# A change to a kernel

A Trainium2 kernel in raw Bass. Each change is traced through the code before it is run; then its result is given, and at the end why.

## The inputs

From the reference program:

~~~python
kernel_name = 'mk_conv_seq_d2_conv_nchw128_r2_251faa'
~~~

The reference program's inputs, by name, type and shape:

~~~text
x: float32 [8, 64, 64, 64]
L0_conv_k_td: float32 [9, 64, 64]
L0_conv_k_dt: float32 [9, 64, 64]
L0_conv_k_lr: float32 [9, 64, 64]
L0_conv_k_rl: float32 [9, 64, 64]
L1_conv_w_fc1: float32 [16, 64]
L1_conv_ln1_w: float32 [16]
L1_conv_ln1_b: float32 [16]
L1_conv_w_fc2: float32 [1600, 16]
L1_conv_ln2_w: float32 [64]
L1_conv_ln2_b: float32 [64]
L1_conv_w_expand: float32 [256, 64]
L1_conv_w_shrink: float32 [64, 256]
L1_conv_grn_gamma: float32 [256]
L1_conv_grn_beta: float32 [256]
~~~

## The kernel

This version passes the check below. Parts that the changes do not touch are left out, as marked.

~~~python
import math
from contextlib import ExitStack
import concourse.bass as bass
from concourse import mybir
F32 = mybir.dt.float32
F32R = mybir.dt.float32r
BF16 = mybir.dt.bfloat16
ALU = mybir.AluOpType
ACT = mybir.ActivationFunctionType
AX = mybir.AxisListType
P = 128
B, C, H, W = 8, 64, 64, 64
TAPS = 9
REACH = 2
OFFSETS = 2 * REACH + 1
WP, HP = W // 2, H // 2
PADDED = WP + 2 * REACH
LINE = B * WP
UNROLL = 12
ROWS_A_LOAD = 4
SLOTS = 4
STAGES = 3
LOADS = H // ROWS_A_LOAD
BG = B // 2
K = 5
KD = 3
CR, CE = C // 4, 4 * C
HALVES = CE // P
EPS = 1e-6
T_GROUP = P // CR
T_GROUPS = -(-K * K // T_GROUP)
UNITS = 2 * B
ROWS = HP // 2
UCOLS = ROWS * W
CROWS = ROWS // 2
COLS = CROWS * W
SUBS = 2
STAT_COLS = UCOLS // 4 // SUBS
XW, XJ = W + K - 1, HP + 2
PE_TAPS = [(1, s) for s in range(K)]
DVE_TAPS = [("cross", 0), ("cross", 1), ("cross", 3), ("cross", 4), ("up", 0), ("up", 4), ("down", 0), ("down", 4),
            ("down", 3), ("cross", 2)]
MIDDLE = [("down", 2), ("up", 2)]
SIDES = [("up", 1), ("down", 1), ("up", 3)]
ACT_TAPS = [MIDDLE + SIDES, MIDDLE[::-1] + SIDES]
def build(nc, x, k_td, k_dt, k_lr, k_rl, fc1, ln1_w, ln1_b, fc2, ln2_w, ln2_b,
          expand, shrink, gamma, beta, out):
    with ExitStack() as ctx:
        ctx.enter_context(nc.allow_non_contiguous_dma(reason="small parameters and rows of images"))
        psum = ctx.enter_context(nc.psum_tensor("psum", [P, 8, 512], F32))
        bank = [psum[:, i, :] for i in range(8)]
        def sb(name, shape, dt=F32):
            return ctx.enter_context(nc.sbuf_tensor(name, shape, dt))
        kept = dict(
            x=sb("x", [P, B, HP, W]),
            ident=sb("ident", [P, P]),
            ident_half=sb("ident_half", [P, C]),
            centre=sb("centre", [P, 2, C]),
            line_sum=sb("line_sum", [P, B, HP]),
# ... lines 60 to 66 left out
            shrink_t=sb("shrink_t", [P, HALVES, C]),
# ... lines 68 to 74 left out
def scans(nc, bank, kept, x, kernels, fc1, ln1_w, ln1_b, fc2, ln2_w, ln2_b,
# ... lines 76 to 80 left out
    with ExitStack() as ctx:
        def sb(name, shape, dt=F32):
            return ctx.enter_context(nc.sbuf_tensor(name, shape, dt))
        def sem(name):
            return ctx.enter_context(nc.semaphore(name))
# ... lines 86 to 120 left out
        N_PARAMS = 15
        counts = [H, H - 1, W, W - 1]
        first = [sum(counts[:s]) for s in range(4)]
        def line(s, r):
            image = by_w if s < 2 else by_h
            if isinstance(r, int):
                return image[:, :, r, :]
            return image[:, :, bass.ds(r, 1), :].rearrange("p b a i -> p b (a i)")
        def kept_line(s, r):
            if s < 3:
                return line(s, r)
            if isinstance(r, int):
                return kept["x"][:, :, :, r]
            return kept["x"][:, :, :, bass.ds(r, 1)].rearrange("p b j a -> p b (j a)")
        head = [n % UNROLL for n in counts]
        def run(engine, s, step):
            for k in range(head[s]):
                step(s, k, (first[s] + k) % SLOTS)
            with engine.Fori(0, counts[s] // UNROLL) as i:
                for u in range(UNROLL):
                    step(s, UNROLL * i + (head[s] + u), (first[s] + head[s] + u) % SLOTS)
        def row_of(s, k):
            return k if s % 2 == 0 else k * -1 + (counts[s] - 1)
        def line_of(s, k):
            return line(s, row_of(s, k))
        block = ctx.enter_context(nc.Block())
        @block.sync
        def _(sp):
            def load(n):
                for g in range(2):
                    sp.dma_start(
                        stage[C * g:C * g + C, n % STAGES, :, :, :].rearrange("c b h w -> c b (h w)"),
                        x[BG * g:BG * g + BG, :, ROWS_A_LOAD * n:ROWS_A_LOAD * (n + 1), :]
                        .rearrange("b c h w -> c b (h w)")).then_inc(x_loaded[n % STAGES], 16)
            def load_taps(s):
                k = kernels[s].rearrange("t i o -> i t o")
                for pi in range(2):
                    for po in range(2):
                        lo = pi - po
                        d0 = 1 if lo < 0 else 0
                        n = OFFSETS - abs(lo)
                        t0 = lo + 2 * d0
                        sp.dma_start(taps[C * pi:C * pi + C, s, d0:d0 + n, po, :],
                                     k[:, t0:t0 + 2 * n - 1:2, :]).then_inc(taps_loaded[s], 16)
# ... lines 165 to 174 left out
            for h in range(2):
# ... lines 176 to 181 left out
                sp.dma_start(ln2[C * h:C * h + C, 1:2],
                             ln2_b.rearrange("(c a) -> c a", a=1)).then_inc(params, 16)
            sp.dma_start(shrink_in[:, :], shrink).then_inc(params, 16)
            sp.dma_start(kept["gamma"][:, :], gamma.rearrange("(m o) -> o m", m=HALVES)).then_inc(params, 16)
            sp.dma_start(kept["beta"][:, :], beta.rearrange("(m o) -> o m", m=HALVES)).then_inc(params, 16)
# ... lines 187 to 209 left out
            def step(s, k, slot):
                n = first[s] + k
                x_line = line_of(s, k)
                pool.wait_ge(high_ready, n + 1)
                pool.tensor_tensor(rest[:, slot % 2, :].rearrange("p (b i) -> p b i", b=B), x_line,
                                   line_hi[:, (slot + 1) % SLOTS, :, REACH:REACH + WP].bitcast(F32),
                                   ALU.subtract).then_inc(rest_ready, 1)
            def add_line(n, last_line):
                pool.wait_ge(line_done, n)
                pool.wait_ge(summed, n - first[3])
                pool.tensor_tensor(line_sum, line_sum, last_line, ALU.add).then_inc(summed, 1)
            def step_and_sum(s, k, slot):
                step(s, k, slot)
                if not isinstance(k, int) or k > 0:
                    add_line(first[s] + k, kept_line(s, k * -1 + counts[s]))
# ... lines 225 to 232 left out
        def _(act):
            def spread(i, n, part):
                g, p, v = part // 2, part % 2, n % STAGES
                load = STAGES * i + n
                rows = (by_w[:, :, ROWS_A_LOAD * load:ROWS_A_LOAD * (load + 1), :] if isinstance(i, int) else
                        by_w[:, :, bass.ds(ROWS_A_LOAD * load, ROWS_A_LOAD), :])
                if part == 0:
                    act.wait_ge(x_loaded[v], 32 * i + 32 * (n // STAGES + 1))
                act.activation(
                    rows[C * p:C * p + C, BG * g:BG * g + BG, :, :].rearrange("c b h i -> c b (h i)"),
                    stage[C * g:C * g + C, v, :, :, :]
                    .rearrange("c b h (i p) -> c b (h i) p", p=2)[:, :, :, p],
                    ACT.Copy).then_inc(x_spread, 1)
            def turn(r, j, hp, count):
                if count is not None:
                    act.wait_ge(line_done, count)
                for p in range(2):
                    o = by_h[C * hp:C * hp + C, :, :, :].rearrange("c b (i p) j -> c b i p j", p=2)
                    if isinstance(j, int):
                        dst = o[:, :, :, p, j]
                    else:
                        dst = o[:, :, :, p, bass.ds(j, 1)].rearrange("c b i a -> c b (i a)")
                    src = (by_w[C * p:C * p + C, :, r, :] if isinstance(r, int) else
                           by_w[C * p:C * p + C, :, bass.ds(r, 1), :].rearrange("c b a i -> c b (a i)"))
                    act.activation(dst, src, ACT.Copy).then_inc(turned, 1)
            def split_taps(s):
                act.wait_ge(taps_loaded[s], 64)
                act.activation(taps_hi[:, s, :, :], taps[:, s, :, :, :].rearrange("p d o c -> p d (o c)"),
                               ACT.Copy).then_inc(later_high, 1)
# ... lines 262 to 273 left out
            def turn_line(i, u):
                turn(i * -UNROLL + (H - u), i * (-UNROLL // 2) + (H - u) // 2, (H - u) % 2,
                     first[1] + u - 1 + UNROLL * i)
# ... lines 277 to 303 left out
            def split_low(s):
                dve.tensor_tensor(taps_lo[:, s, :, :], taps[:, s, :, :, :].rearrange("p d o c -> p d (o c)"),
                                  taps_hi[:, s, :, :].bitcast(F32), ALU.subtract).then_inc(taps_ready, 1)
            def split_later(s):
                dve.wait_ge(later_high, s)
                split_low(s)
# ... lines 310 to 314 left out
            def prepare_constants():
                dve.wait_ge(consts, 1)
                dve.memset(kept["pick"][0:C, SUBS - 1:SUBS], 1.0 / C)
                dve.memset(kept["pick"][C:P, 2 * SUBS - 1:2 * SUBS], 1.0 / C)
                dve.wait_ge(ident_ready, 1)
                dve.tensor_tensor(kept["ident_half"][:, :], ident[:, 0:C], ident[:, C:P], ALU.add)
                dve.wait_ge(params, 16 * N_PARAMS)
                for hp in range(2):
                    half = slice(C * hp, C * hp + C)
                    dve.tensor_scalar(kept["centre"][half, hp, :], ident[half, half], 1.0 / C, ln2[half, 0:1],
                                      ALU.subtract, ALU.mult)
            part = slice(REACH, REACH + WP)
            as_lines = lambda t: t.rearrange("p (b i) -> p b i", b=B)
            def keep_line(s, k, slot):
                made = (slot + 1) % SLOTS
                dve.wait_ge(low_ready, first[s] + k + 1)
                dve.tensor_tensor(kept_line(s, row_of(s, k)), line_hi[:, made, :, part].bitcast(F32),
                                  line_lo[:, made, :, part].bitcast(F32), ALU.add).then_inc(line_done, 1)
            def high(s, k, slot):
                n = first[s] + k
                x_line = line_of(s, k)
                dve.lower_ap(x_line)
                if not isinstance(n, int) or n >= SLOTS:
                    dve.wait_ge(line_done, n - SLOTS + 1)
                dve.wait_ge(main_done, n + 1)
                dve.scalar_tensor_tensor(out=line_hi[:, (slot + 1) % SLOTS, :, part],
                                         in0=as_lines(line_ps[slot][:, 0:LINE]), scalar=0.0,
                                         in1=x_line, op0=ALU.max, op1=ALU.add).then_inc(high_ready, 1)
            def low(s, k, slot):
                n = first[s] + k
                dve.wait_ge(rest_ready, n + 1)
                dve.wait_ge(low_done, n + 1)
                dve.scalar_tensor_tensor(out=line_lo[:, (slot + 1) % SLOTS, :, part],
                                         in0=as_lines(line_ps[slot][:, 0:LINE]), scalar=0.0,
                                         in1=as_lines(rest[:, slot % 2, :]), op0=ALU.max,
                                         op1=ALU.add).then_inc(low_ready, 1)
            def low_then_high(s, k, slot):
                low(s, k, slot)
                high(s, k + 2, (slot + 2) % SLOTS)
                keep_line(s, k, slot)
# ... lines 355 to 380 left out
        def _(pe):
            def main_product(s, k, slot):
                n = first[s] + k
                if not isinstance(n, int) or n > 0:
                    pe.wait_ge(high_ready, n)
                for d in range(OFFSETS):
                    mm = pe.matmul(line_ps[slot][:, 0:LINE], taps_hi[:, s, d, :],
                                   line_hi[:, slot, :, d:d + WP], start=(d == 0), stop=(d == OFFSETS - 1))
                mm.then_inc(main_done, 1)
            def low_products(s, k, slot):
                n = first[s] + k
# ... lines 392 to 397 left out
                for d in range(OFFSETS):
                    mm = pe.matmul(line_ps[slot][:, 0:LINE], taps_hi[:, s, d, :],
                                   line_lo[:, slot, :, d:d + WP], start=False, stop=(d == OFFSETS - 1),
                                   skip_group_check=True)
                mm.then_inc(low_done, 1)
            def step(s, k, slot):
                main_product(s, k + 1, (slot + 1) % SLOTS)
                low_products(s, k, slot)
            def scan(s):
                main_product(s, 0, first[s] % SLOTS)
                for k in range(head[s] - 1):
                    step(s, k, (first[s] + k) % SLOTS)
                with pe.Fori(0, counts[s] // UNROLL) as i:
                    for u in range(UNROLL):
                        step(s, UNROLL * i + (head[s] - 1 + u), (first[s] + head[s] - 1 + u) % SLOTS)
                pe.wait_ge(high_ready, first[s] + counts[s])
                low_products(s, counts[s] - 1, (first[s] + counts[s] - 1) % SLOTS)
            def prepare():
# ... lines 416 to 424 left out
                for g in range(T_GROUPS):
                    n = min(P, K * K * CR - g * P)
                    mm = pe.transpose(prep_ps[2][0:n, g * P:(g + 1) * P], fc2_in[:, g * P:g * P + n], ident[:, :])
                mm.then_inc(prep_mm, 1)
            pe.wait_ge(line_zero, 1)
            pe.wait_ge(taps_ready, 1)
# ... lines 431 to 439 left out
def block_two(nc, psum, kept, out):
    x = kept["x"]
    conv_ps, exp_ps, out_ps, stat_ps = psum[:, 0:4, :], psum[:, 4:6, :], psum[:, 6, :], psum[:, 7, :]
    acc = conv_ps.rearrange("p (u c) (j w) -> p u (c j) w", u=2, w=W)
    with ExitStack() as ctx:
        def sb(name, shape, dt=F32):
            return ctx.enter_context(nc.sbuf_tensor(name, shape, dt))
        def sem(name):
            return ctx.enter_context(nc.semaphore(name))
        N_DVE, N_ACT = len(DVE_TAPS) + 1, len(ACT_TAPS[0])
        PART_STEPS = N_ACT - 1
        VAR_STEPS = 2
        WIDE = 3
        INNERS = 2
        EXP_SETS = 2
        LAST = UNITS - 1
        FREE_CONV = 4 * (LAST - 1)
        RESP_STEPS = 5
        x_hi = sb("x_hi", [P, 2, ROWS, XW], F32R)
        x_lo = sb("x_lo", [P, 2, ROWS, XW], F32R)
        dyn_hi = sb("dyn_hi", [P, 2, len(PE_TAPS), 2, C], F32R)
        dyn_lo = sb("dyn_lo", [P, 2, len(PE_TAPS), 2, C], F32R)
        crossed = sb("crossed", [P, 2, ROWS, W])
        prod = sb("prod", [P, PART_STEPS, ROWS, W])
        part = sb("part", [P, 2, ROWS, W])
        spread = part[:, 0, :, :].rearrange("p j w -> p (j w)").rearrange("p (g k c) -> p g k c", k=SUBS, c=P)
        last_wide = prod[:, :, :, :].rearrange("p (m h) j w -> p m h (j w)", m=HALVES)
        inner = sb("inner", [P, INNERS, ROWS, W])
        squares = sb("squares", [P, UCOLS])
        mean_sq = sb("mean_sq", [P, STAT_COLS])
        var = sb("var", [P, STAT_COLS])
        std = sb("std", [P, STAT_COLS])
        rstd = sb("rstd", [P, 2, STAT_COLS])
        rstd_wide = sb("rstd_wide", [P, UCOLS])
        normed = sb("normed", [P, UCOLS])
        dump = sb("dump", [P, 2 * UCOLS], BF16)
        wide = sb("wide", [P, HALVES, 2, WIDE, UCOLS])
        energy = sb("energy", [P, HALVES, 3])
        resp = sb("resp", [P, 6, HALVES])
        shrink_now = sb("shrink_now", [P, HALVES, C])
        expand_w = sb("expand_w", [P, HALVES, P])
# ... lines 481 to 493 left out
        rstd_dram = nc.dram_tensor("rstd_dram", [2, P, STAT_COLS], F32, kind="Internal").ap()
# ... lines 495 to 518 left out
        var_step = sem("var_step")
        std_ready = sem("std_ready")
# ... lines 521 to 525 left out
        normed_ready = sem("normed_ready")
# ... lines 527 to 531 left out
        resp_step = sem("resp_step")
        resp_mean = sem("resp_mean")
        out_done = sem("out_done")
        finished = sem("finished")
        stored = sem("stored")
        SLOTS_RUN = range(-1, UNITS)
        def place(u, kind, col):
            b, h = u // 2, u % 2
            dw = col - 2
            w0, w1 = max(0, -dw), min(W, W - dw)
            j0, j1 = ROWS * h, ROWS * (h + 1)
            if kind == "up":
                lo = max(j0, 1)
                return (x[:, b, lo - 1:j1 - 1, w0 + dw:w1 + dw], slice(lo - j0, ROWS), slice(w0, w1),
                        tap_all[:, col, b:b + 1])
            if kind == "down":
                hi = min(j1, HP - 1)
                return (x[:, b, j0 + 1:hi + 1, w0 + dw:w1 + dw], slice(0, hi - j0), slice(w0, w1),
                        tap_all[:, (K - 1) * K + col, b:b + 1])
            return crossed[:, h, :, w0 + dw:w1 + dw], slice(0, ROWS), slice(w0, w1), tap_cross[:, col, b:b + 1]
        def exp_set(e):
            first = 4 if e < FREE_CONV else (4, 0)[(e - FREE_CONV) % EXP_SETS]
            return psum[:, first:first + 2, :]
        def out_bank(k):
            if k < 2 * (LAST - 3):
                return out_ps
            return psum[:, (6, 7, 6, 7, 4, 5, 0, 1)[k - 2 * (LAST - 3)], :]
        gamma_ps = stat_ps[:, 2 * STAT_COLS + 4:2 * STAT_COLS + 4 + HALVES]
        factor_ps = stat_ps[:, 2 * STAT_COLS + 8:2 * STAT_COLS + 8 + HALVES]
        def grown(u):
            return wide[:, :, :, u % WIDE, :] if u < LAST else last_wide
        def resp_col(b):
            return stat_ps[:, 2 * STAT_COLS:2 * STAT_COLS + 1] if b < B - 1 else psum[:, 3, 0:1]
        block = ctx.enter_context(nc.Block())
        @block.sync
        def _(sp):
            o = out.rearrange("b c (j p) w -> b p c j w", p=2)
            def cross(u):
                b, h = u // 2, u % 2
                if u >= 2:
                    sp.wait_ge(tap_step, N_DVE * (u - 1))
                lo, hi = max(ROWS * h - 1, 0), min(ROWS * (h + 1) + 1, HP)
                sp.dma_start(crossed[0:C, h, ROWS - (ROWS * (h + 1) - 1 - lo):ROWS, :],
                             x[C:P, b, lo:ROWS * (h + 1) - 1, :]).then_inc(crossed_loaded[h], 16)
                sp.dma_start(crossed[C:P, h, 0:hi - ROWS * h - 1, :],
                             x[0:C, b, ROWS * h + 1:hi, :]).then_inc(crossed_loaded[h], 16)
            def store(u):
                b, j = u // 2, ROWS * (u % 2)
                sp.wait_ge(finished, 2 * (u + 1))
                for p in range(2):
                    sp.dma_start(o[b, p][:, j:j + ROWS, :], x[C * p:C * p + C, b, j:j + ROWS, :]).then_inc(stored, 16)
            def store_chunk(u, c):
                b, j = u // 2, ROWS * (u % 2) + CROWS * c
                sp.wait_ge(finished, 2 * u + c + 1)
                for p in range(2):
                    sp.dma_start(o[b, p][:, j:j + CROWS, :], x[C * p:C * p + C, b, j:j + CROWS, :]).then_inc(stored, 16)
            def spread_rstd(u):
# ... lines 589 to 593 left out
                if u > 0:
                    sp.wait_ge(normed_ready, u)
                rows = rstd_dram[u % 2].rearrange("(g q) n -> g (q n)", g=4)
                for h in range(2):
# ... lines 598 to 610 left out
            for u in range(LAST - 1, UNITS):
                for c in range(2):
                    store_chunk(u, c)
            sp.wait_ge(stored, 32 * (UNITS + 2))
        @block.gpsimd
        def _(pool):
# ... lines 617 to 620 left out
            def split_high(u):
                pool.wait_ge(conv_done, 2 * (u - 1))
                pool.tensor_copy(x_hi[:, u % 2, :, 2:2 + W],
                                 x[:, u // 2, ROWS * (u % 2):ROWS * (u % 2 + 1), :]).then_inc(xhi_ready, 1)
            def split_low(u):
                pool.wait_ge(xhi_ready, u + 1)
                pool.tensor_tensor(x_lo[:, u % 2, :, 2:2 + W], x[:, u // 2, ROWS * (u % 2):ROWS * (u % 2 + 1), :],
                                   x_hi[:, u % 2, :, 2:2 + W].bitcast(F32), ALU.subtract).then_inc(xlo_ready, 1)
            def add_part(u, rows, cols, other):
                dst = part[:, u % 2, rows, cols]
                pool.tensor_tensor(dst, dst, other, ALU.add).then_inc(part_step, 1)
            def add_product(u, n):
                _, rows, cols, _ = place(u, *ACT_TAPS[u % 2][n])
                pool.wait_ge(prod_ready, N_ACT * u + n + 1)
                if u + n > 1:
                    pool.wait_ge(part_step, PART_STEPS * u + n - 1)
                add_part(u, rows, cols, prod[:, n - 1, rows, cols])
            def make_dyn(b):
                shape = [P, 2 * len(PE_TAPS), C]
                diagonal = kept["ident_half"][:, :].rearrange("p (a c) -> p a c", a=1).to_broadcast(shape)
                if b >= 2:
                    pool.wait_ge(conv_done, 4 * (b - 1))
                for t, full in ((tap_hi, dyn_hi), (tap_lo, dyn_lo)):
                    t = t[:, b, :, :].bitcast(F32).rearrange("p t (o a) -> p (t o) a", a=1).to_broadcast(shape)
                    last = pool.tensor_tensor(full[:, b % 2, :, :, :].rearrange("p t o c -> p (t o) c"),
                                              diagonal, t, ALU.mult)
                last.then_inc(dyn_ready, 1)
            def norm(u):
                pool.wait_ge(rstd_spread, 32 * (u + 1))
                if u > 0:
                    pool.wait_ge(exp_done, 4 * u)
                image = inner[:, u % INNERS, :, :].rearrange("p j w -> p (j w)")
                pool.tensor_tensor(normed[:, :], image, rstd_wide[:, :], ALU.mult).then_inc(normed_ready, 1)
            pool.wait_ge(taps_known, 1)
            pool.wait_ge(dyn_ready, 1)
            def make_spread():
                pool.wait_ge(tap_step, N_DVE * LAST)
                for k in range(SUBS):
                    row = kept["ident"][:, :].rearrange("p (g h k a) -> p g h k a", g=4, k=SUBS, a=1)[:, :, 0:2, k, :]
                    pool.tensor_copy(spread[:, :, k, :].rearrange("p g (h c) -> p g h c", c=C),
                                     row.to_broadcast([P, 4, 2, C])).then_inc(spread_made, 1)
            for s in range(UNITS):
                e = s - 2
                if e >= 0:
                    norm(e)
                for n in range(1, N_ACT):
                    add_product(s, n)
                if s + 2 < UNITS:
                    split_high(s + 2)
                    split_low(s + 2)
# ... lines 671 to 675 left out
        def _(act):
            def split_high(u):
                act.activation(x_hi[:, u % 2, :, 2:2 + W], x[:, u // 2, ROWS * (u % 2):ROWS * (u % 2 + 1), :],
                               ACT.Copy).then_inc(xhi_ready, 1)
            def product(u, n):
                src, rows, cols, weight = place(u, *ACT_TAPS[u % 2][n])
                if n == 0:
                    if u > 1:
                        act.wait_ge(tap_step, N_DVE * (u - 1))
                    dst = part[:, u % 2, rows, cols]
                else:
                    if u >= 1:
                        act.wait_ge(part_step, PART_STEPS * (u - 1) + n)
                    dst = prod[:, n - 1, rows, cols]
                act.activation(dst, src, ACT.Copy, scale=weight).then_inc(prod_ready, 1)
            def square(u):
                act.wait_ge(tap_step, N_DVE * (u + 1))
                if u > 0:
                    act.wait_ge(stats_done, u)
                act.activation(squares[:, :], inner[:, u % INNERS, :, :].rearrange("p j w -> p (j w)"),
                               ACT.Square).then_inc(squared, 1)
            def square_mean(u):
                act.wait_ge(stats_done, u + 1)
                act.activation(mean_sq[:, :], stat_ps[:, 0:STAT_COLS], ACT.Square).then_inc(mean_squared, 1)
            def root(u):
                act.wait_ge(var_step, VAR_STEPS * (u + 1))
                if u > 0:
                    act.wait_ge(rstd_ready, u)
                act.activation(std[:, :], var[:, :], ACT.Sqrt, bias=eps_col[:, :]).then_inc(std_ready, 1)
            def root_energy(b):
                act.wait_ge(energy_summed, b + 1)
                if b > 0:
                    act.wait_ge(resp_step, RESP_STEPS * b)
                act.activation(resp[:, 1, :], resp[:, 0, :], ACT.Sqrt).then_inc(resp_root, 1)
            def gelu(u, m, c):
                act.wait_ge(exp_done, 4 * u + 2 * m + c + 1)
                if m == 0 and WIDE <= u < LAST:
                    act.wait_ge(out_done, 2 * (u - WIDE) + c + 1)
                act.activation(grown(u)[:, m, :, c * COLS:(c + 1) * COLS], exp_set(4 * u + 2 * m + c),
                               ACT.Gelu, bias=expand_bias[:, m:m + 1]).then_inc(gelu_done, 1)
            def add_squares(u, m):
                b, h = u // 2, u % 2
                act.wait_ge(gelu_done, 4 * u + 2 * (m + 1))
                if h == 0 and b > 0:
                    act.wait_ge(energy_summed, b)
                if u + m > 0:
                    act.wait_ge(energy_ready, 2 * u + m)
                act.activation(dump[:, :].rearrange("p (a n) -> p a n", a=2),
                               grown(u)[:, m, :, :], ACT.Square,
                               accum_out=energy[:, m, h:h + 1]).then_inc(energy_ready, 1)
# ... lines 726 to 771 left out
        def _(dve):
            n_chain = [0]
            def link(ins):
                n_chain[0] += 1
                ins.then_inc(chain, 1)
                dve.wait_ge(chain, n_chain[0])
            def split_low(u):
                dve.wait_ge(xhi_ready, u + 1)
                dve.tensor_tensor(x_lo[:, u, :, 2:2 + W], x[:, 0, ROWS * u:ROWS * (u + 1), :],
                                  x_hi[:, u, :, 2:2 + W].bitcast(F32), ALU.subtract).then_inc(xlo_first, 1)
            def make_dyn():
                shape = [P, 2 * len(PE_TAPS), C]
                diagonal = kept["ident_half"][:, :].rearrange("p (a c) -> p a c", a=1).to_broadcast(shape)
                for t, full, ready in ((tap_hi, dyn_hi, dyn_first), (tap_lo, dyn_lo, dyn_ready)):
                    t = t[:, 0, :, :].bitcast(F32).rearrange("p t (o a) -> p (t o) a", a=1).to_broadcast(shape)
                    dve.tensor_tensor(full[:, 0, :, :, :].rearrange("p t o c -> p (t o) c"),
                                      diagonal, t, ALU.mult).then_inc(ready, 1)
            def add_part(u):
                dve.wait_ge(part_step, PART_STEPS * (u + 1))
                dve.wait_ge(tap_step, N_DVE * u + N_DVE - 1)
                if u >= INNERS:
                    dve.wait_ge(normed_ready, u - INNERS + 1)
                dve.scalar_tensor_tensor(out=inner[:, u % INNERS, :, :], in0=part[:, u % 2, :, :], scalar=1.0,
                                         in1=acc[:, u % 2, :, :], op0=ALU.mult, op1=ALU.add).then_inc(tap_step, 1)
            def take_tap(u, i):
                if i == N_DVE - 1:
                    return add_part(u) if u > 0 else add_first_part()
                src, rows, cols, weight = place(u, *DVE_TAPS[i])
                if i == 0:
                    dve.wait_ge(conv_done, 1 if u == 0 else 2 * (u + 1))
                    dve.wait_ge(crossed_loaded[u % 2], 32 * (u // 2 + 1))
                else:
# ... lines 804 to 809 left out
            def second_chunk():
                dve.wait_ge(crossed_loaded[0], 32)
                src, rows, cols, weight = place(0, *DVE_TAPS[-1])
                first_acc = out_ps.rearrange("p (j w) -> p j w", w=W)
                link(dve.tensor_scalar(first_acc[:, 0:rows.stop - CROWS, cols], src[:, CROWS - rows.start:rows.stop - rows.start, :],
                                       weight, None, ALU.mult))
                for i in range(N_DVE - 2):
                    src, rows, cols, weight = place(0, *DVE_TAPS[i])
                    here = first_acc[:, 0:rows.stop - CROWS, cols]
                    ins = dve.scalar_tensor_tensor(out=here, in0=src[:, CROWS - rows.start:rows.stop - rows.start, :],
                                                   scalar=weight, in1=here, op0=ALU.mult, op1=ALU.add)
                    link(ins)
            def add_first_part():
                dve.wait_ge(part_step, PART_STEPS)
                dve.wait_ge(conv_done, 2)
                dve.wait_ge(tap_step, N_DVE - 1)
                second = inner[:, 0, CROWS:ROWS, :]
                link(dve.scalar_tensor_tensor(out=second, in0=part[:, 0, CROWS:ROWS, :], scalar=1.0,
                                              in1=out_ps.rearrange("p (j w) -> p j w", w=W), op0=ALU.mult, op1=ALU.add))
                link(dve.scalar_tensor_tensor(out=second, in0=second, scalar=1.0, in1=acc[:, 0, CROWS:ROWS, :],
                                              op0=ALU.mult, op1=ALU.add))
                dve.scalar_tensor_tensor(out=inner[:, 0, 0:CROWS, :], in0=part[:, 0, 0:CROWS, :], scalar=1.0,
                                         in1=acc[:, 0, 0:CROWS, :], op0=ALU.mult, op1=ALU.add).then_inc(tap_step, 1)
            def make_var(u):
                dve.wait_ge(mean_squared, u + 1)
                if u > 0:
                    dve.wait_ge(std_ready, u)
                squares_mean = stat_ps[:, STAT_COLS:2 * STAT_COLS]
                dve.tensor_tensor(var[:, :], squares_mean, mean_sq[:, :], ALU.subtract).then_inc(var_step, 1)
                dve.wait_ge(var_step, VAR_STEPS * u + 1)
                dve.scalar_tensor_tensor(out=var[:, :], in0=var[:, :], scalar=0.0, in1=squares_mean, op0=ALU.max,
                                         op1=ALU.min).then_inc(var_step, 1)
            def make_rstd(u):
                dve.wait_ge(std_ready, u + 1)
                if u > 1:
                    dve.wait_ge(rstd_stored[u % 2], 16 * (u // 2))
                dve.reciprocal(rstd[:, u % 2, :], std[:, :]).then_inc(rstd_ready, 1)
            def norm(c):
                dve.wait_ge(wide_done, c + 1)
                dve.tensor_tensor(squares[:, c * COLS:(c + 1) * COLS],
                                  inner[:, LAST % INNERS, c * CROWS:(c + 1) * CROWS, :].rearrange("p j w -> p (j w)"),
                                  psum[:, 2 + c, :], ALU.mult).then_inc(normed_ready, 1)
            def add_squares(u, m):
                dve.wait_ge(gelu_done, 4 * u + 2 * (m + 1))
                dve.wait_ge(energy_ready, 2 * u + m)
                dve.wait_ge(energy_summed, u // 2)
                image = grown(u)[:, m, :, :]
                dve.tensor_tensor_reduce(dump[:, :].rearrange("p (a n) -> p a n", a=2), image, image, 1.0, 0.0,
                                         ALU.mult, ALU.add, energy[:, m, u % 2:u % 2 + 1]).then_inc(energy_ready, 1)
            def add_squares_chunk(c):
                dve.wait_ge(gelu_done, 4 * LAST + 3 + c)
                dve.wait_ge(energy_ready, 2 * LAST + 1 + c)
                image = grown(LAST)[:, 1, :, c * COLS:(c + 1) * COLS]
                dve.tensor_tensor_reduce(dump[:, 0:2 * COLS].rearrange("p (a n) -> p a n", a=2), image, image, 1.0, 0.0,
                                         ALU.mult, ALU.add, energy[:, 1, 1 + c:2 + c]).then_inc(energy_ready, 1)
            def sum_energy(b):
                dve.wait_ge(energy_ready, 4 * (b + 1) + (b == B - 1))
                dve.tensor_reduce(resp[:, 0, :], energy[:, :, :], AX.X, ALU.add).then_inc(energy_summed, 1)
            def respond(b):
                n = RESP_STEPS * b
                dve.wait_ge(resp_mean, b + 1)
                dve.tensor_scalar(resp[:, 2, 0:1], resp_col(b), EPS, None, ALU.add).then_inc(resp_step, 1)
                dve.wait_ge(resp_step, n + 1)
                dve.reciprocal(resp[:, 3, 0:1], resp[:, 2, 0:1]).then_inc(resp_step, 1)
                dve.wait_ge(resp_step, n + 2)
                gamma, factor = (gamma_ps, factor_ps) if b < B - 1 else (kept["gamma"][:, :], resp[:, 5, :])
                dve.scalar_tensor_tensor(out=resp[:, 4, :], in0=resp[:, 1, :], scalar=resp[:, 3, 0:1],
                                         in1=gamma, op0=ALU.mult, op1=ALU.mult).then_inc(resp_step, 1)
                dve.wait_ge(resp_step, n + 3)
                dve.tensor_scalar(factor, resp[:, 4, :], 1.0, None, ALU.add).then_inc(resp_step, 1)
                dve.wait_ge(resp_step, n + 4)
                shape = [P, HALVES, C]
                dve.tensor_tensor(shrink_now[:, :, :], kept["shrink_t"][:, :, :],
                                  factor.rearrange("p (m a) -> p m a", a=1).to_broadcast(shape),
                                  ALU.mult).then_inc(resp_step, 1)
            def finish(u, c):
                k = 2 * u + c
                b, j = u // 2, ROWS * (u % 2) + CROWS * c
                dve.wait_ge(out_done, k + 1)
                here = x[:, b, j:j + CROWS, :].rearrange("p j w -> p (j w)")
                dve.scalar_tensor_tensor(out=here, in0=out_bank(k), scalar=out_bias[:, :], in1=here,
                                         op0=ALU.add, op1=ALU.add).then_inc(finished, 1)
            dve.memset(energy[:, :, 2:3], 0.0)
            dve.tensor_reduce(pooled[:, :], kept["line_sum"][:, :, :], AX.X, ALU.add).then_inc(pooled_ready, 1)
            dve.memset(crossed[0:C, 0, 0, :], 0.0)
            dve.tensor_copy(gamma_ps, kept["gamma"][:, :])
            link(dve.memset(crossed[C:P, 1, ROWS - 1, :], 0.0))
            dve.wait_ge(pool_mm, 1)
            link(dve.tensor_reduce(hid_stat[:, 0:1], out_ps[0:B, 0:CR], AX.X, ALU.add))
            link(dve.tensor_scalar(hid_stat[:, 0:1], hid_stat[:, 0:1], 1.0 / CR, None, ALU.mult))
            link(dve.tensor_scalar(hid[:, 0, :], out_ps[0:B, 0:CR], hid_stat[:, 0:1], None, ALU.subtract))
            dve.tensor_tensor_reduce(hid[:, 1, :], hid[:, 0, :], hid[:, 0, :], 1.0, 0.0, ALU.mult, ALU.add,
                                     hid_stat[:, 1:2]).then_inc(hid_var, 1)
            dve.wait_ge(hid_sd, 1)
# ... lines 904 to 911 left out
            dve.tensor_tensor(hid_own[:, :, :],
                              out_ps[:, 2 * CR:2 * CR + B].rearrange("p (a b) -> p a b", a=1).to_broadcast(shape),
                              kept["own_t"][:, :].rearrange("p (t a) -> p t a", a=1).to_broadcast(shape),
                              ALU.mult).then_inc(own_ready, 1)
            split_low(0)
            split_low(1)
# ... lines 918 to 933 left out
            for s in SLOTS_RUN:
                w, n, v = s - 1, s - 3, s - 5
                taken = [0]
                def take(n):
                    if s in range(UNITS):
                        for i in range(taken[0], min(taken[0] + n, N_DVE)):
                            take_tap(s, i)
                    taken[0] += n
                take(2)
                if v >= 0:
                    finish(v, 0)
                take(2)
                if n in range(UNITS) and n % 2 == 1:
                    sum_energy(n // 2)
                if w in range(UNITS):
                    make_var(w)
                take(1)
                if w in range(UNITS):
                    make_rstd(w)
                take(1)
                if v >= 0:
                    finish(v, 1)
                take(1)
                if n in range(UNITS) and n % 2 == 1:
                    respond(n // 2)
                take(N_DVE)
            add_squares(LAST - 2, 1)
            sum_energy(B - 2)
            make_var(LAST)
            finish(LAST - 4, 0)
            make_rstd(LAST)
            finish(LAST - 4, 1)
            respond(B - 2)
            norm(0)
            norm(1)
            add_squares(LAST - 1, 1)
            finish(LAST - 3, 0)
            add_squares(LAST, 0)
            add_squares_chunk(0)
            add_squares_chunk(1)
            sum_energy(B - 1)
            finish(LAST - 3, 1)
            respond(B - 1)
            for u in (LAST - 2, LAST - 1, LAST):
                for c in range(2):
                    finish(u, c)
        @block.tensor
        def _(pe):
            pe.wait_ge(pooled_ready, 1)
            pe.matmul(out_ps[0:B, 0:CR], pooled[:, :], kept["fc1_t"][:, :], start=True, stop=True).then_inc(pool_mm, 1)
            def fold_weights():
                for m in range(HALVES):
                    pe.matmul(exp_ps[:, 0, m * P:(m + 1) * P], kept["centre"][:, :, :].rearrange("p o c -> p (o c)"),
                              kept["expand_t"][:, m, :], start=True, stop=True)
                for m in range(HALVES):
                    pe.matmul(exp_ps[:, 1, m:m + 1], kept["expand_t"][0:C, m, :], kept["ln2"][0:C, 1:2], start=True, stop=True)
                for hp in range(2):
                    for m in range(HALVES):
                        mm = pe.matmul(exp_ps[C * hp:C * hp + C, 1, HALVES:HALVES + 1], kept["shrink_t"][:, m, :],
                                       kept["beta"][:, m:m + 1], start=(m == 0), stop=(m == HALVES - 1))
                mm.then_inc(weights_mm, 1)
            pe.wait_ge(hid_ready, 1)
            pe.matmul(out_ps[:, 2 * CR:2 * CR + B],
# ... lines 997 to 999 left out
            for g in range(T_GROUPS):
                n = min(T_GROUP, K * K - T_GROUP * g)
                mm = pe.matmul(stat_ps[:, g * T_GROUP * B:(g * T_GROUP + n) * B], kept["fc2_t"][0:n * CR, g, :],
                               hid_own[0:n * CR, 0:n, :].rearrange("k t b -> k (t b)"), start=True, stop=True)
            mm.then_inc(pool_mm, 1)
            fold_weights()
            PIECES = 3
            def convolve(u, piece):
# ... lines 1008 to 1030 left out
                if piece == PIECES - 1:
                    mm.then_inc(conv_done, 1)
            def statistics(u):
                pe.wait_ge(squared, u + 1)
                if u > 0:
                    pe.wait_ge(var_step, VAR_STEPS * u)
                flat = inner[:, u % INNERS, :, :].rearrange("p j w -> p (j w)")
                for n, image in enumerate((flat, squares)):
                    for k in range(SUBS):
                        for g in range(4):
                            at = (g * SUBS + k) * STAT_COLS
                            mm = pe.matmul(stat_ps[32 * g:32 * g + 32, n * STAT_COLS:(n + 1) * STAT_COLS],
                                           kept["pick"][:, SUBS - 1 - k:SUBS - 1 - k + 32],
                                           image[:, at:at + STAT_COLS], start=(k == 0), stop=(k == SUBS - 1))
                mm.then_inc(stats_done, 1)
            def widen(c):
                if c == 0:
                    pe.wait_ge(rstd_ready, UNITS)
                    pe.wait_ge(spread_made, SUBS)
                    pe.wait_ge(tap_step, N_DVE * UNITS)
                for g in range(2):
                    for k in range(SUBS):
                        at = (g * SUBS + k) * STAT_COLS
                        mm = pe.matmul(psum[:, 2 + c, at:at + STAT_COLS], spread[:, 2 * c + g, k, :], rstd[:, LAST % 2, :],
                                       start=True, stop=True)
                mm.then_inc(wide_done, 1)
            def expand(u, m, c):
                e = 4 * u + 2 * m + c
                if e == 0:
                    pe.wait_ge(weights_ready, 1)
                if m == 0 and (c == 0 or u == LAST):
                    pe.wait_ge(normed_ready, u + 1 + c)
                if e == FREE_CONV + 1:
                    pe.wait_ge(tap_step, N_DVE * LAST)
                if 0 < e <= FREE_CONV:
                    pe.wait_ge(gelu_done, e)
                elif e >= FREE_CONV + EXP_SETS:
                    pe.wait_ge(gelu_done, e - EXP_SETS + 1)
                for hp in range(2):
                    half = slice(C * hp, C * hp + C)
                    image = normed if u < LAST else squares
                    mm = pe.matmul(exp_set(e)[:, hp, :], expand_w[half, m, :], image[half, c * COLS:(c + 1) * COLS],
                                   start=True, stop=True)
                mm.then_inc(exp_done, 1)
            def respond(b):
                pe.wait_ge(resp_root, b + 1)
                if b > 0:
                    pe.wait_ge(resp_step, RESP_STEPS * b)
                for m in range(HALVES):
                    mm = pe.matmul(resp_col(b), kept["mean_ce"][:, :].to_broadcast([P, P]), resp[:, 1, m:m + 1],
                                   start=(m == 0), stop=(m == HALVES - 1))
                mm.then_inc(resp_mean, 1)
            def shrink(u, c):
                k = 2 * u + c
                b, q = k // 4, k % 4
                if q == 0:
                    pe.wait_ge(resp_step, RESP_STEPS * (b + 1))
                elif k < 2 * (LAST - 3) + 1:
                    pe.wait_ge(finished, k)
                elif k < 4 * (B - 1):
                    pe.wait_ge(finished, k - 1)
                for m in range(HALVES):
                    for hp in range(2):
                        mm = pe.matmul(out_bank(k)[C * hp:C * hp + C, :], shrink_now[:, m, :],
                                       grown(u)[:, m, hp, c * COLS:(c + 1) * COLS],
                                       start=(m == 0), stop=(m == HALVES - 1))
                mm.then_inc(out_done, 1)
            for s in SLOTS_RUN:
                u, w, e, n, v = s + 1, s - 1, s - 2, s - 3, s - 5
                def conv(piece):
                    if u < UNITS:
                        convolve(u, piece)
                def at_e(m, c):
                    if e in range(UNITS):
                        expand(e, m, c)
                def at_v(c):
                    if v >= 0:
                        shrink(v, c)
                at_v(0)
                conv(0)
                conv(1)
                if w in range(UNITS):
                    statistics(w)
                at_e(0, 0)
# ... lines 1115 to 1117 left out
                conv(3)
                if n in range(UNITS) and n % 2 == 1:
                    respond(n // 2)
                at_e(1, 0)
                conv(4)
                conv(5)
                at_e(1, 1)
            shrink(LAST - 4, 0)
            statistics(LAST)
            expand(LAST - 1, 0, 0)
            expand(LAST - 1, 0, 1)
            shrink(LAST - 4, 1)
            respond(B - 2)
            widen(0)
            widen(1)
            expand(LAST - 1, 1, 0)
            expand(LAST - 1, 1, 1)
            expand(LAST, 0, 0)
            expand(LAST, 0, 1)
            shrink(LAST - 3, 0)
            expand(LAST, 1, 0)
            expand(LAST, 1, 1)
            shrink(LAST - 3, 1)
            shrink(LAST - 2, 0)
            shrink(LAST - 2, 1)
            respond(B - 1)
            for u in (LAST - 1, LAST):
                for c in range(2):
                    shrink(u, c)
_INS = ['x', 'L0_conv_k_td', 'L0_conv_k_dt', 'L0_conv_k_lr', 'L0_conv_k_rl', 'L1_conv_w_fc1', 'L1_conv_ln1_w',
        'L1_conv_ln1_b', 'L1_conv_w_fc2', 'L1_conv_ln2_w', 'L1_conv_ln2_b', 'L1_conv_w_expand',
        'L1_conv_w_shrink', 'L1_conv_grn_gamma', 'L1_conv_grn_beta']
_OUT = ((8, 64, 64, 64), 'float32')
def kernel(**inputs):
    import numpy as _np
    import concourse.bacc as _bacc
    from concourse import mybir as _mybir
    from concourse.bass_utils import run_bass_kernel_spmd as _run
    nc = _bacc.Bacc("TRN2", target_bir_lowering=False, num_devices=1)
    arrays, args = {}, []
    for name in _INS:
        a = _np.ascontiguousarray(inputs[name])
        arrays[f"in_{name}_dram"] = a
        args.append(nc.dram_tensor(f"in_{name}_dram", a.shape, _mybir.dt.from_np(a.dtype), kind="ExternalInput").ap())
    shape, dtype = _OUT
    args.append(nc.dram_tensor("out_0_dram", shape, _mybir.dt.from_np(_np.dtype(dtype)), kind="ExternalOutput").ap())
# ... lines 1164 to 1167 left out
~~~

## The check

Each version is built for the chip and then run in the instruction-level simulator with its race detector on. The run must end, and the outputs must be finite and agree with the reference within bounds. A version can fail by a data race, a semaphore race, a deadlock, NaN or inf, wrong values, a read of memory that it has not written, or a refusal by the build. The simulator fills memory that was never written with NaN and refuses most reads of bytes that still belong to an earlier tile.

## Change 1, to the kernel above

~~~diff
--- before.py
+++ after.py
@@ -453,7 +453,7 @@
         INNERS = 2
         EXP_SETS = 2
         LAST = UNITS - 1
-        FREE_CONV = 4 * (LAST - 1)
+        FREE_CONV = 4 * (LAST - 2)
         RESP_STEPS = 5
         x_hi = sb("x_hi", [P, 2, ROWS, XW], F32R)
         x_lo = sb("x_lo", [P, 2, ROWS, XW], F32R)
@@ -555,11 +555,15 @@
         def out_bank(k):
             if k < 2 * (LAST - 3):
                 return out_ps
-            return psum[:, (6, 7, 6, 7, 4, 5, 0, 1)[k - 2 * (LAST - 3)], :]
+            return psum[:, (6, 7, 2, 6, 4, 5, 0, 1)[k - 2 * (LAST - 3)], :]
         gamma_ps = stat_ps[:, 2 * STAT_COLS + 4:2 * STAT_COLS + 4 + HALVES]
         factor_ps = stat_ps[:, 2 * STAT_COLS + 8:2 * STAT_COLS + 8 + HALVES]
         def grown(u):
             return wide[:, :, :, u % WIDE, :] if u < LAST else last_wide
+        last_shrink = var[:, :].rearrange("p (m c) -> p m c", m=HALVES)
+        late_normed = crossed[:, 0, :, :].rearrange("p j w -> p (j w)")
+        def normed_of(u):
+            return normed[:, :] if u < LAST - 1 else late_normed if u == LAST - 1 else squares[:, :]
         def resp_col(b):
             return stat_ps[:, 2 * STAT_COLS:2 * STAT_COLS + 1] if b < B - 1 else psum[:, 3, 0:1]
         block = ctx.enter_context(nc.Block())
@@ -647,10 +651,10 @@
                 last.then_inc(dyn_ready, 1)
             def norm(u):
                 pool.wait_ge(rstd_spread, 32 * (u + 1))
-                if u > 0:
+                if 0 < u < LAST - 1:
                     pool.wait_ge(exp_done, 4 * u)
                 image = inner[:, u % INNERS, :, :].rearrange("p j w -> p (j w)")
-                pool.tensor_tensor(normed[:, :], image, rstd_wide[:, :], ALU.mult).then_inc(normed_ready, 1)
+                pool.tensor_tensor(normed_of(u), image, rstd_wide[:, :], ALU.mult).then_inc(normed_ready, 1)
             pool.wait_ge(taps_known, 1)
             pool.wait_ge(dyn_ready, 1)
             def make_spread():
@@ -879,7 +883,7 @@
                 dve.tensor_scalar(factor, resp[:, 4, :], 1.0, None, ALU.add).then_inc(resp_step, 1)
                 dve.wait_ge(resp_step, n + 4)
                 shape = [P, HALVES, C]
-                dve.tensor_tensor(shrink_now[:, :, :], kept["shrink_t"][:, :, :],
+                dve.tensor_tensor(shrink_now[:, :, :] if b < B - 1 else last_shrink, kept["shrink_t"][:, :, :],
                                   factor.rearrange("p (m a) -> p m a", a=1).to_broadcast(shape),
                                   ALU.mult).then_inc(resp_step, 1)
             def finish(u, c):
@@ -957,10 +961,10 @@
                 if n in range(UNITS) and n % 2 == 1:
                     respond(n // 2)
                 take(N_DVE)
+            finish(LAST - 4, 0)
             add_squares(LAST - 2, 1)
             sum_energy(B - 2)
             make_var(LAST)
-            finish(LAST - 4, 0)
             make_rstd(LAST)
             finish(LAST - 4, 1)
             respond(B - 2)
@@ -972,8 +976,8 @@
             add_squares_chunk(0)
             add_squares_chunk(1)
             sum_energy(B - 1)
+            respond(B - 1)
             finish(LAST - 3, 1)
-            respond(B - 1)
             for u in (LAST - 2, LAST - 1, LAST):
                 for c in range(2):
                     finish(u, c)
@@ -1068,8 +1072,7 @@
                     pe.wait_ge(gelu_done, e - EXP_SETS + 1)
                 for hp in range(2):
                     half = slice(C * hp, C * hp + C)
-                    image = normed if u < LAST else squares
-                    mm = pe.matmul(exp_set(e)[:, hp, :], expand_w[half, m, :], image[half, c * COLS:(c + 1) * COLS],
+                    mm = pe.matmul(exp_set(e)[:, hp, :], expand_w[half, m, :], normed_of(u)[half, c * COLS:(c + 1) * COLS],
                                    start=True, stop=True)
                 mm.then_inc(exp_done, 1)
             def respond(b):
@@ -1088,10 +1091,10 @@
                 elif k < 2 * (LAST - 3) + 1:
                     pe.wait_ge(finished, k)
                 elif k < 4 * (B - 1):
-                    pe.wait_ge(finished, k - 1)
+                    pe.wait_ge(finished, min(k - 1, 2 * (LAST - 3) + 1))
                 for m in range(HALVES):
                     for hp in range(2):
-                        mm = pe.matmul(out_bank(k)[C * hp:C * hp + C, :], shrink_now[:, m, :],
+                        mm = pe.matmul(out_bank(k)[C * hp:C * hp + C, :], (shrink_now if b < B - 1 else last_shrink)[:, m, :],
                                        grown(u)[:, m, hp, c * COLS:(c + 1) * COLS],
                                        start=(m == 0), stop=(m == HALVES - 1))
                 mm.then_inc(out_done, 1)
@@ -1132,15 +1135,15 @@
             widen(1)
             expand(LAST - 1, 1, 0)
             expand(LAST - 1, 1, 1)
+            shrink(LAST - 3, 0)
             expand(LAST, 0, 0)
             expand(LAST, 0, 1)
-            shrink(LAST - 3, 0)
             expand(LAST, 1, 0)
             expand(LAST, 1, 1)
             shrink(LAST - 3, 1)
             shrink(LAST - 2, 0)
+            respond(B - 1)
             shrink(LAST - 2, 1)
-            respond(B - 1)
             for u in (LAST - 1, LAST):
                 for c in range(2):
                     shrink(u, c)
~~~

### Trace

1. The hunks, in order.
- `FREE_CONV` goes from 56 to 4*13 = 52. This alters `exp_set` (banks 4-5 and 0-1) and the waits in `expand`.
- `out_bank` for k = 24..31 becomes 6,7,2,6,4,5,0,1; k=26 moves to bank 2 and k=27 to bank 6.
- New names: `last_shrink` over `var`, `late_normed` over `crossed[:, 0]`, and `normed_of`.
- Pool `norm(14)` loses its wait on `exp_done` and writes `late_normed`.
- DVE `respond(7)` writes `last_shrink`.
- DVE `finish(11, 0)` moves ahead of `add_squares(13, 1)`, and `respond(7)` ahead of `finish(12, 1)`.
- `expand` reads `normed_of(u)`.
- The `finished` wait in `shrink` is capped at 25, and b=7 reads `last_shrink`.
- PE: `shrink(12, 0)` goes before `expand(15, 0, 0)`, and `respond(7)` before `shrink(13, 1)`.

2. Expansion banks. Early trips, e < 52, use banks 4-5. Unit 13 has e=52..55: e=52 uses 4-5, e=53 uses 0-1, e=54 uses 4-5, e=55 uses 0-1. Unit 15 has e=60..63 on 4-5, 0-1, 4-5, 0-1, as before, since 52 and 56 have equal parity. Is bank 0-1 free at e=53? `acc` gives banks 0-1 to even units and 2-3 to odd units. Unit 14 is the last even one, and its last read is `add_part(14)`, which raises `tap_step` to 165. The line `if e == FREE_CONV + 1: pe.wait_ge(tap_step, N_DVE * LAST)` now fires at e=53 and waits for 165. Unit 13 is expanded at s=15, where u=16 and `conv` does nothing. DVE may be on unit 15's taps, but those are in banks 2-3.

3. Reuse waits. e=52 waits `gelu_done` 52. e=54 waits 53, which is the gelu of e=52, the former user of 4-5. e=55 waits 54, the gelu of e=53. e=56 waits 55. Each set is emptied before it is written again.

4. `late_normed`: [P, 16, 64] flattens to 1024 contiguous F32 words, the size of `normed`. Who else touches `crossed[:, 0]`? `place` returns it only for "cross" taps, and every entry of `ACT_TAPS` is up or down, so in the printed lines DVE is its only reader. The last reader is unit 14; unit 15 uses `crossed[:, 1]`. Pool's `norm(14)` waits `rstd_spread` 480. Behind that count stand `rstd_ready` 15, `std_ready` 15, `var_step` 30, `mean_squared` 15, `stats_done` 15, `squared` 15, and at last `act.wait_ge(tap_step, N_DVE * (u + 1))` = 165. So unit 14's taps are complete. `spread_rstd` is partly left out; its store and load waits are unchanged. The DMA that filled the half was waited on through `crossed_loaded[0]` before tap 0.

5. Does the dropped `exp_done` wait expose anything? It kept `normed` until unit 13 had been expanded. `norm(14)` no longer writes `normed`. `norm(13)` still waits `exp_done` 52. `rstd_wide` is only read there, and unit 15 is widened by PE. `inner[:, 0]` is not rewritten after unit 14. `make_spread` has its own wait, `tap_step` 165, which covers the read of `part[:, 0]`. `expand(13, 0, 0)` needs `normed_ready` 14 and `expand(14, 0, 0)` needs 15, both from Pool. DVE's two increments need `wide_done`, issued by PE after `expand(14, 0, 0)` has passed its wait of 15, so no wait is met by the wrong increment.

6. `last_shrink`: `var` has 128 columns and 2*64 = 128, F32 in SBUF, legal as a DVE output and a PE operand. The last write as `var` is `make_var(15)`, and its last reader is ACT's `root(15)`. `make_rstd(15)` waits `std_ready` 16 on DVE long before `respond(7)`. PE reads it at k=28 after `resp_step` 40. The separate bytes matter: k=27 may still read `shrink_now` while DVE is in `respond(7)`.

7. `respond(7)` on PE writes `psum[:, 3, 0:1]`. Could DVE's `norm(1)` still be reading bank 3? `expand(15, 0, 1)` stands earlier on PE and waits `normed_ready` 17, so that read is finished.

8. Output banks.
- k=24, bank 6: waits `resp_step` 35. DVE issues `finish(11, 1)` before `respond(6)`. The Trainium skill describes the vector queue as strict FIFO and says a next op starts once the pipe is empty, while warning that this drain does not make same-engine data visible. Here the order needed is only of the PSUM read before the later increment. That order is the same one as before.
- k=25, bank 7: the last use of `factor_ps` is the fifth step of `respond(6)`, already covered by 35. The wait is min(24, 25) = 24.
- k=26, bank 2: its former content is `widen(0)`, read by `norm(0)`. PE waited for `normed_ready` 16 at `expand(15, 0, 0)`. No expansion set contains bank 2.
- k=27, bank 6: needs the k=24 finish, `finished` 25. The wait is min(26, 25) = 25, exactly enough.
- k=28..31, banks 4,5,0,1: `resp_step` 40 follows `sum_energy(7)`, which needs `energy_ready` 33 and so `gelu_done` 64. Both expansion sets are empty.
While DVE reads bank 7 for k=25, PE may write 6, and then 4; neither is the bank being read. The k=26 finish reads bank 2 and no later product writes it.

9. Is there a cycle from the DVE moves? `respond(7)` on DVE waits `resp_mean` 8, from PE after k=26, which wants `finished` 25. DVE reaches that in `finish(12, 0)`, ahead of `respond(7)`. k=25 wants 24. Had the old wait of 26 stayed at k=27, it would still be behind PE's `respond(7)`, so there is no loop there either. PE's `respond(7)` wants `resp_root` 8, from energies that depend on the expansions of unit 15, all earlier on PE.

10. The early `finish(11, 0)` waits `out_done` 23, the first tail instruction of PE. Reaching it needs `expand(13, 1, 1)`, whose wait is now `gelu_done` 54. Could ACT hold the gelu of e=53 behind a DVE tail result? ACT's order is in lines left out and unchanged, and formerly DVE's tail began with `gelu_done` 56, so no gelu of unit 13 can depend on the DVE tail. The shrink itself wants `finished` 22, reached at s=15 with v=10.

11. PE's `shrink(12, 0)` before `expand(15, 0, 0)` waits `resp_step` 35. `expand(15, 0, 0)` already needed `norm(0)`, which DVE issues after `respond(6)`, so the earlier position adds no new dependence. Finishes still run in ascending k, so `store_chunk` counts keep their meaning.

12. Shapes and names. `normed_of(u)[half, c * COLS:(c + 1) * COLS]` gives 64 partitions by 512 F32 in SBUF for all three buffers, one bank per product. `crossed` and `var` are defined above the aliases. There is no new allocation.

13. Weighing. No fault was found in the printed lines. The riskiest access is Pool's write of `late_normed` over `crossed[:, 0]` without `exp_done`; it is closed by `act.wait_ge(tap_step, N_DVE * (u + 1))` behind `rstd_spread` 480. Next is k=27 in bank 6, closed by `min(k - 1, 2 * (LAST - 3) + 1)` = 25. A hidden use of `FREE_CONV` or `crossed` in left-out lines remains the residual risk. The forecast is a pass.

Verdict before the run: it passes the check (chance of passing: 88 in 100).

### Result

The version failed with a data race.

~~~text
PsumBankConflict: PSUM bank conflict (core 0): PE WRITE(psum) and the earlier DVE READ(psum) both use PSUM bank 7, partitions 0-31, and nothing orders them: the earlier instruction is DVE instruction #1105 and engine PE is only synchronized with DVE instructions through #1104.
Prior Instruction I-5819 : DVE TensorTensor wait:S[std_ready]>=15 out=[dt.float32@var_set:[[128, 128], [1, 128]]] in=[dt.float32@psum_set+3712:[[4096, 128], [1, 128]], dt.float32@mean_sq_set:[[128, 128], [1, 128]]] op=AluOpType.subtract  update:S[var_step]++1
Current Instruction I-7044 :  PE Matmult wait:S[resp_step]>=30 out=[dt.float32@psum_set+3840:[[4096, 128], [1, 1]]] in=[dt.float32@resp_set+2:[[12, 128], [1, 1]], dt.float32@mean_ce_set:[[1, 128], [0, 128]]] start_tensor_calc=True stop_tensor_calc=False tile_size=(128, 128) tile_position=(0, 0) 
~~~

## Trying a fix

The earlier access, `psum_set+3712`, is bank 7 column 128: the subtraction of `make_var(15)`, DVE #1105. The PE write at `psum_set+3840`, column 256, waiting `resp_step` 30, is `respond(6)`. Formerly PE's `shrink(11, 1)` waited `finished` 23, and `finish(11, 0)` stood behind `make_var(LAST)` on DVE, so that count covered its PSUM reads. Moving `finish(LAST - 4, 0)` ahead removed this cover. The remaining `resp_root` 7 reaches back only to `sum_energy(6)`, which matches #1104. `make_var` also reads bank 7 in its second instruction, and ACT's `square_mean(15)` reads it too. A repair needs PE to wait for `var_step` 2*16 = 32, which covers all three. Placed in `respond`, for b = 6 only, it leaves the early finish in place. No later printed PE write lacks such cover.

~~~diff
--- before.py
+++ after.py
@@ -1078,4 +1078,6 @@
             def respond(b):
                 pe.wait_ge(resp_root, b + 1)
+                if b == B - 2:
+                    pe.wait_ge(var_step, VAR_STEPS * UNITS)
                 if b > 0:
                     pe.wait_ge(resp_step, RESP_STEPS * b)
~~~

Count 32 is raised by the second instruction of `make_var(15)`, which follows both DVE reads and waits for `mean_squared` 16. PE has already issued `statistics(LAST)`, and before the change it waited behind the same work through `finished` 23, so no cycle is expected. No further increment of `var_step` exists. The remaining risk is a second conflict hidden by the first, in the bank 2 or bank 6 reuse or in left-out lines. Chance of passing: 88 in 100.

The patched version passed the check.

The run confirms that ordering PE's `respond(6)` behind both steps of `make_var(15)` closes the conflict, and no second fault showed; the patched version was not run on a chip. This is a cure. It gives up only the overlap of `respond(6)` with `make_var(15)`. The wait for `var_step` 32 is not the only possible repair: putting `finish(LAST - 4, 0)` back after `make_var(LAST)` should serve too, but would undo that move.

## Why change 1 failed

The rule is the message's: one PSUM bank and quadrant may not be used by two engines with no order between them. The Trainium skill's PSUM page agrees, even at disjoint columns, with an error and mostly wrong data for the reader. Before the change the place of `finish(LAST - 4, 0)` in DVE's queue was the protection. A chip would be harmed whenever the two accesses overlap.

The trace in hindsight. What steps 9, 10 and 11 state holds, but they leave a gap. Step 9 asks about a cycle and does not mention `finish(LAST - 4, 0)`. Steps 10 and 11 asked of its move only whether `out_done` 23 could be reached and whether the finishes stayed in ascending order. That an earlier `finished` increment takes nothing away from its waiters was assumed without a check. Listing who waits for that count, and what DVE had issued before it, would have shown the lost order, since the printed definitions put both `squares_mean` and `resp_col(6)` in `stat_ps`.

Step 8 looked at bank 7 for the k=25 output and for `factor_ps`, but never visited PE's `respond(6)` as a writer of that bank. Step 7 examined the same function for b=7, in bank 3, but not for b=6. Step 13's "No fault was found in the printed lines" therefore came from an incomplete list of the bank's users. Its forecast of a pass was false, and the risk was not confined to left-out lines, because both accesses and the moved call are printed.

To carry over. When an instruction that increments a semaphore moves earlier on its queue, list every wait for that count and check which instructions it jumped over were ordered only through it. Compare accesses of two engines to PSUM by bank and quadrant rather than by column.
